# A change to a kernel

A Trainium2 kernel in raw Bass. Each change is traced through the code before it is run; then its result is given, and at the end why.

## The inputs

From the reference program:

~~~python
kernel_name = 'mk_prb_d1_jaxref_r4_88d2cc'
~~~

The reference program's inputs, by name, type and shape:

~~~text
L0_attn_x: float32 [16, 512, 256]
L0_attn_Wq: float32 [256, 256]
L0_attn_Wk: float32 [256, 256]
L0_attn_Wv: float32 [256, 256]
L0_attn_Wo: float32 [256, 256]
L0_attn_qn_w: float32 [16]
L0_attn_kn_w: float32 [16]
L0_ffn_centroids: float32 [8, 256]
L0_ffn_ln_g: float32 [256]
L0_ffn_ln_b: float32 [256]
L0_ffn_w1: float32 [8, 256, 1024]
L0_ffn_b1: float32 [8, 1024]
L0_ffn_w2: float32 [8, 1024, 256]
L0_ffn_b2: float32 [8, 256]
~~~

## The kernel

This version passes the check below. Parts that the changes do not touch are left out, as marked.

~~~python
import numpy as np
import concourse.bass as bass
from concourse import mybir
from contextlib import ExitStack
F32 = mybir.dt.float32
F32R = mybir.dt.float32r
BF16 = mybir.dt.bfloat16
I32 = mybir.dt.int32
U32 = mybir.dt.uint32
ALU = mybir.AluOpType
ACT = mybir.ActivationFunctionType
AX = mybir.AxisListType
B, N, D = 16, 512, 256
H, DH = 16, 16
E, F = 8, 1024
T = B * N
C = T // E
P = 128
NT = T // P
CH = N // P
KD = D // P
NFC = F // P
LN_EPS = 1e-5
# ... lines 24 to 28 left out
CAND = 2 ** BITS - 1
# ... lines 30 to 32 left out
STEPS = HIGH_STEPS + LOW_STEPS
# ... lines 34 to 36 left out
STEP = [UNIT * 2.0 ** (BITS * i) for i in reversed(range(HIGH_STEPS))] + [2.0 ** (BITS * i) for i in reversed(range(LOW_STEPS))]
PRODUCTS = ((0, 0), (0, 1), (1, 0))
HS = 32
PERIODS = 8
RING = 6
XRING = 10
XB = 3
VW = DH + 1
SCORE_FROM = 2
ROUTE = 32
ROUNDS = STEPS + 1
COLS = NT // PERIODS
def build(nc, a, out):
    with ExitStack() as top:
        k = {}
        for name, shape, dt in (("ident", [P, P], F32), ("gain", [P, KD], F32), ("offset", [P, KD], F32),
                                ("order_rows", [P, NT], I32), ("eps_ln", [P, CH], F32), ("half", [P, 2 * CH], F32)):
            k[name] = top.enter_context(nc.sbuf_tensor(name, shape, dt))
# ... lines 55 to 73 stand in the diff
    x_batch = a["x"].rearrange("b (c p) d -> b p c d", p=P)
    out_batch = out.rearrange("(b c p) d -> b p c d", c=CH, p=P)
    parts_dram = nc.dram_tensor("parts", (2, 2, 2, P, N), F32, kind="Internal").ap()
    shift_dram = nc.dram_tensor("shifts", (2, 32, P), F32, kind="Internal").ap()
    with ExitStack() as ctx:
        def sb(name, shape, dt=F32):
# ... lines 80 to 82 left out
        def sem(name):
            return ctx.enter_context(nc.semaphore(name))
        ctx.enter_context(nc.allow_low_precision(reason="counts of at most NT tokens are exact in bfloat16"))
        w = {n: [sb(f"w{n}{i}", [P, KD, D], F32R) for i in range(2)] for n in "qkvo"}
        qk_row = sb("qk_row", [P, 2, DH])
        wq_row = sb("wq_row", [P, DH])
        flag_f = sb("flag_f", [1, 1])
        flag = sb("flag", [1, 1], I32)
        eps_rms = sb("eps_rms", [P, 1])
        cent = sb("cent", [P, KD, E])
        centg = sb("centg", [P, KD, 32])
        oc = sb("oc", [P, E])
        xb = [sb(f"xb{i}", [P, CH, D]) for i in range(XB)]
        st = [sb(f"st{i}", [P, CH, 6]) for i in range(2)]
        mv = [sb(f"mv{i}", [P, CH, 2]) for i in range(2)]
        veps = [sb(f"veps{i}", [P, CH]) for i in range(2)]
        rstd = [sb(f"rstd{i}", [P, CH]) for i in range(2)]
        var2 = [sb(f"var2{i}", [P, CH]) for i in range(2)]
        rstd2 = [sb(f"rstd2{i}", [P, CH]) for i in range(2)]
        xT = [sb(f"xT{i}", [P, KD, N]) for i in range(XRING)]
        sT = sb("sT", [P, CH, 32])
        sm = sb("sm", [P, CH, E])
        xh = [sb(f"xh{i}", [P, KD, N], F32R) for i in range(2)]
        xl = [sb(f"xl{i}", [P, KD, N], F32R) for i in range(2)]
        raw = [sb(f"raw{u}", [P, 2, N]) for u in range(2)]
        sq = sb("sq", [P, 2, N])
        ssq = sb("ssq", [P, 64])
        lg = sb("lg", [P, 64])
        rs = [sb(f"rs{u}", [P, 64]) for u in range(2)]
        full = sb("full", [P, 2, N])
        hi = sb("hi", [P, 2, N], F32R)
        lo = sb("lo", [P, 2, N], F32R)
        stack = {n: [sb(f"st{n}{u}", [P, 4, N], F32R) for u in range(2)] for n in "qk"}
# ... lines 116 to 128 left out
        tokens = sb("tokens", [P, NT])
        ones_h = sb("ones_h", [P, P], BF16)
        below = sb("below", [P, P], BF16)
        cand = sb("cand", [P, STEPS, CAND])
# ... lines 133 to 151 left out
        slot_div = sb("slot_div", [P, NT], I32)
        slot_p = sb("slot_p", [P, NT])
        slot_t = sb("slot_t", [P, NT])
        iota = sb("iota", [P, P])
        S = [ps(f"S{i}", [P, 2, N]) for i in range(2)]
        pv = ps("pv", [P, N])
# ... lines 158 to 170 stand in the diff
        s_out = [sem(f"s_out{i}") for i in range(2)]
        g_mm, g_red, g_neg, g_turn, g_shf, g_shh, g_shl, g_out, g_in = (
            sem(f"g_{n}") for n in ("mm", "red", "neg", "turn", "shf", "shh", "shl", "out", "in"))
        r_split, r_key, r_ge, r_pc, r_cnt, r_dg, r_best, r_ch, r_tie, r_sel, r_rank, r_place, r_last, r_col, r_order = (
            sem(f"r_{n}") for n in ("split", "key", "ge", "pc", "cnt", "dg", "best", "ch", "tie", "sel", "rank", "place", "last",
                                    "col", "order"))
        land = {n: xT[6 + i][:, 0, :].rearrange("p (d f) -> p d f", d=KD) for i, n in enumerate("qkvo")}
        offb = sq[:, 0, 0:KD * P].rearrange("p (d f) -> p d f", d=KD)
        hot_p = [raw[i][:, :, :].rearrange("p n t -> p (n t)").rearrange("p (t q) -> p t q", t=COLS) for i in range(2)]
        hot_t = [sq[:, i, :].rearrange("p (t q) -> p t q", t=COLS) for i in range(2)]
        word = xb[0][:, 0:2, :].rearrange("p c d -> p (c d)").bitcast(I32)
        part = xb[1][:, 0:2, :].rearrange("p c d -> p (c d)").bitcast(I32)
        low = xb[2][:, 0:2, :].rearrange("p c d -> p (c d)").rearrange("p (e t) -> p e t", e=E)
        high_key, low_key = R[:, 5 * NT:6 * NT], R[:, 6 * NT:7 * NT]
        CONSTS = 8
        def load_x(e, m):
# ... lines 187 to 202 stand in the diff
                e.dma_start(stack[n][u][64 * h + DH * r:64 * h + DH * (r + 1), :, :].bitcast(F32),
                            src[h]).then_inc(s_stack[u], 16)
# ... lines 205 to 218 stand in the diff
                e.dma_start(shift_dram[i], sh[i][:, :].bitcast(F32)).then_inc(g_out, 16)
            e.wait_ge(g_out, 32 * (n + 1))
            for i in range(2):
                src = shift_dram[i].rearrange("(p e c) q -> e p (c q)", e=2, c=CH)
                for h in range(2):
                    row = 64 * h + 48 + i
                    e.dma_start(stack["q"][u][row:row + 1, :, :].bitcast(F32), src[h:h + 1]).then_inc(g_in, 16)
# ... lines 226 to 236 stand in the diff
            load_x(e, 2)
            e.wait_ge(c_flag, 2)
# ... lines 239 to 273 stand in the diff
            for d in range(KD):
                for j in range(4):
                    ins = e.matmul(R[32 * j:32 * j + 32, 0:P], centg[:, d, :],
                                   xT[m % XRING][:, d, :].rearrange("p (c q) -> p c q", c=CH)[:, :, 32 * j:32 * j + 32],
                                   start=(d == 0), stop=(d == KD - 1))
            ins.then_inc(s_sc, 1)
        def project_qk(e, nb, i):
            u, n = i // 2, "qk"[i % 2]
            e.wait_ge(s_xl, 2 * nb + 2)
            if i >= 2:
                e.wait_ge(s_raw, 4 * nb + i - 1)
            elif nb >= 3:
                e.wait_ge(s_ao, 2 * (nb - 3) + i + 1)
            elif nb:
                e.wait_ge(s_v, 2 * (nb - 1) + i + 1)
            for j in range(6):
                d, (pw, px) = j // 3, PRODUCTS[j % 3]
                ins = e.matmul(W[i % 2][:, :], w[n][pw][:, d, u * P:(u + 1) * P], (xh, xl)[px][nb % 2][:, d, :],
                               start=(j == 0), stop=(j == 5))
            ins.then_inc(s_proj, 1)
        def project_v(e, nb, i):
            e.wait_ge(s_xl, 2 * nb + 2)
            e.wait_ge(s_raw, 4 * nb + 3 + i)
            for c in range(2):
                at = (2 * i + c) * P
                for j in range(6):
                    d, (px, pw) = j // 3, PRODUCTS[j % 3]
                    ins = e.matmul(W[i][:, c * D:(c + 1) * D], (xh, xl)[px][nb % 2][:, d, at:at + P], w["v"][pw][:, d, :],
                                   start=(j == 0), stop=(j == 5))
            ins.then_inc(s_vp, 1)
        def project_o(e, b, i):
            e.wait_ge(s_onl, 2 * b + 2)
            if b + 2 < B:
                e.wait_ge(s_v, 2 * (b + 2) + i + 1)
# ... lines 308 to 328 left out
        def weigh(e, t):
            b, u, g, c = t // 16, t // 8 % 2, t // 4 % 2, t % 4
            e.wait_ge(s_exp, 2 * t + 2)
            if t % 16 == 0:
                e.wait_ge(s_v, 2 * b + 2)
            if c == 0 and t:
                e.wait_ge(s_oT, t // 4)
            if t == 0:
                e.wait_ge(c_ocs, 1)
# ... lines 338 to 341 left out
        def shift_tensor(e, n, u):
# ... lines 343 to 351 left out
            e.transpose(S[0][0:32, 0, 0:P], mx[:, :, :, :].rearrange("p a b c -> p (a b c)"), k["ident"][:, :]).then_inc(g_turn, 1)
            e.wait_ge(g_shl, n + 1)
            e.wait_ge(g_in, 64 * (n + 1))
        def route_tensor(e, ex, i):
            if i == 0 and ex:
# ... lines 357 to 361 left out
                e.matmul(R[:, 2 * NT:3 * NT], ones_h[:, :], sel[:, :], start=True, stop=True).then_inc(r_rank, 1)
            if ex == E - 1:
                e.matmul(R[:, 3 * NT:4 * NT], below[:, :], sel_last[:, :], start=True, stop=True)
                e.matmul(R[:, 4 * NT:5 * NT], ones_h[:, :], sel_last[:, :], start=True, stop=True).then_inc(r_rank, 1)
            elif i < STEPS:
                e.wait_ge(r_pc, STEPS * ex + i + 1)
                e.matmul(R[:, 0:CAND], ones_h[:, :], part_cnt[:, :], start=True, stop=True).then_inc(r_cnt, 1)
            else:
# ... lines 370 to 372 left out
                e.matmul(R[:, 2 * NT:3 * NT], ones_h[:, :], eq[:, :], start=True, stop=True).then_inc(r_tie, 1)
        def order_tensor(e, i):
            e.wait_ge(r_col, i + 1)
            for t in range(COLS):
                ins = e.matmul(R[:, 0:NT], hot_p[i % 2][:, t, :], hot_t[i % 2][:, t, :],
                               start=(i == 0 and t == 0), stop=(i == PERIODS - 1 and t == COLS - 1))
            ins.then_inc(r_order, 1)
        def tensor_program(e):
            e.wait_ge(c_const, 16 * CONSTS)
            turn_x(e, 0, 0)
            turn_x(e, 0, 1)
# ... lines 384 to 404 stand in the diff
                    at = PERIODS * b + kk
                    if kk % 4 == 0:
                        with e.If(needed > 0):
                            u = kk // 4
                            e.wait_ge(s_stack[u], 192 * (b + 1))
# ... lines 410 to 437 left out
                    if nb == B:
                        order_tensor(e, kk)
            weigh(e, 16 * B - 2)
            weigh(e, 16 * B - 1)
            project_o(e, B - 1, 0)
            project_o(e, B - 1, 1)
        def evict_xT(e, m, d):
            e.wait_ge(s_turn, 2 * m + d + 1)
# ... lines 446 to 451 stand in the diff
            if n:
                e.wait_ge(s_rs, n)
# ... lines 454 to 460 stand in the diff
            if b:
                e.wait_ge(s_out[i], 16 * b)
            e.activation(ao[i][:, :, :].rearrange("p c d -> p (c d)"), W[i][:, :], ACT.Copy).then_inc(s_ao, 1)
        def put_out(e, b, i):
            e.wait_ge(s_ao, 2 * b + i + 1)
            e.dma_start(out_batch[b][:, 2 * i:2 * i + 2, :], ao[i][:, :, :]).then_inc(s_out[i], 16)
        def softmax(e, n):
            e.wait_ge(s_qk, n + 1)
            if n >= RING:
# ... lines 470 to 488 stand in the diff
                nb = b + 1
                for kk in range(PERIODS):
                    at = PERIODS * b + kk
                    if scored(at - 2) is not None:
                        evict_xT(e, scored(at - 2), 0)
                    if scored(at - 3) is not None:
                        evict_xT(e, scored(at - 3), 1)
                        if scored(at - 3) + XB < B:
# ... lines 497 to 508 left out
            for i in range(2):
                evict_o(e, B - 1, i)
                put_out(e, B - 1, i)
        def moments(e, m):
            e.wait_ge(s_x[m % XB], 16 * (m // XB + 1))
            if m >= 2:
                e.wait_ge(s_mv, m - 1)
            for c in range(CH):
# ... lines 517 to 540 stand in the diff
                            ALU.mult).then_inc(s_sm, 1)
            e.wait_ge(s_sm, m + 1)
            e.tensor_tensor(scores[:, :, CH * m:CH * (m + 1)].rearrange("p e c -> p c e"), sm[:, :, :],
                            oc[:, :].unsqueeze(1).broadcast_to([P, CH, E]), ALU.add).then_inc(s_score, 1)
        def turn_raw(e, nb, i):
# ... lines 546 to 552 stand in the diff
            e.wait_ge(s_sq, 2 * n + 2)
# ... lines 554 to 565 stand in the diff
                e.wait_ge(s_pv, 16 * (nb - 1))
            e.tensor_copy(v[nb % 2][:, 2 * i:2 * i + 2, :, 0:DH],
                          W[i][:, :].rearrange("p (c h d) -> p c h d", c=2, h=H)).then_inc(s_v, 1)
        def denominators(e, b, q):
            n = 4 * b + q
# ... lines 571 to 573 left out
            e.transpose(oT[n % 2][:, :, :].rearrange("p r w -> p (r w)"), pv[:, :]).then_inc(s_oT, 1)
            e.wait_ge(s_oT, n + 1)
            e.reciprocal(rden[n % 2][:, :], oT[n % 2][:, :, DH]).then_inc(s_rden, 1)
# ... lines 577 to 582 left out
        def shift_vector(e, n):
# ... lines 584 to 588 left out
            e.tensor_scalar(mx[:, :, :, :], mx[:, :, :, :], -1.0, None, ALU.mult).then_inc(g_neg, 1)
# ... lines 590 to 594 left out
            e.tensor_tensor(sh[1][:, :], shf[:, :], sh[0][:, :].bitcast(F32), ALU.subtract).then_inc(g_shl, 1)
        def split_scores(e):
            words = scores[:, :, :].rearrange("p e t -> p (e t)")
            e.wait_ge(s_score, B)
# ... lines 599 to 602 left out
            e.tensor_scalar(part, word, LOW_BITS, None, ALU.arith_shift_right).then_inc(r_split, 1)
            e.wait_ge(r_split, 3)
            e.tensor_scalar(words, part, UNIT, None, ALU.mult).then_inc(r_split, 1)
# ... lines 606 to 608 left out
        def ask(e, ex, i):
            n = STEPS * ex + i
            if i == 0:
# ... lines 612 to 615 left out
                e.scalar_tensor_tensor(high_key, taken[:, :], TAKEN, scores[:, ex, :], ALU.mult, ALU.add).then_inc(r_key, 1)
                e.memset(best[:, :], START).then_inc(r_key, 1)
                e.wait_ge(r_key, 4 * ex + 2)
            elif i == HIGH_STEPS:
                e.wait_ge(r_best, n)
                e.scalar_tensor_tensor(low_key, high_key, best[:, 0:1], low[:, ex, :], ALU.subtract, ALU.add).then_inc(r_key, 1)
# ... lines 622 to 627 left out
            e.scalar_tensor_tensor(ge[:, :, :], key.unsqueeze(1).broadcast_to([P, CAND, NT]), best[:, 0:1],
                                   cand[:, i, :].unsqueeze(2).broadcast_to([P, CAND, NT]), ALU.subtract, ALU.is_ge).then_inc(r_ge, 1)
            e.wait_ge(r_ge, n + 1)
            e.tensor_reduce(part_cnt[:, :], ge[:, :, :], AX.X, ALU.add).then_inc(r_pc, 1)
        def answer(e, ex, i):
            n = STEPS * ex + i
            e.wait_ge(r_cnt, n + 1)
            e.tensor_scalar(gem[:, :], R[:, 0:CAND], float(C), None, ALU.is_ge, ALU.add, accum_out=digit[:, :]).then_inc(r_dg, 1)
            e.wait_ge(r_dg, n + 1)
            e.scalar_tensor_tensor(best[:, :], digit[:, :], STEP[i], best[:, :], ALU.mult, ALU.add).then_inc(r_best, 1)
        def choose(e, ex):
# ... lines 639 to 643 left out
            e.tensor_reduce(gt_cnt[:, :], gt[:, :], AX.X, ALU.add).then_inc(r_ch, 1)
        def choose_ties(e, ex):
            e.wait_ge(r_tie, ex + 1)
            e.tensor_scalar(need[:, :], R[:, 0:1], -1.0, float(C), ALU.mult, ALU.add).then_inc(r_place, 1)
            e.tensor_tensor_scan(csum[:, 1:1 + NT], R[:, 2 * NT:3 * NT], zero[:, :], 0.0, ALU.add, ALU.add).then_inc(r_place, 1)
            e.wait_ge(r_place, 8 * ex + 2)
            e.tensor_tensor(rank[:, :], R[:, NT:2 * NT], csum[:, 0:NT], ALU.add).then_inc(r_place, 1)
            e.wait_ge(r_place, 8 * ex + 3)
            e.scalar_tensor_tensor(tie[:, :], rank[:, :], need[:, 0:1], eq[:, :], ALU.is_lt, ALU.mult).then_inc(r_place, 1)
            e.wait_ge(r_place, 8 * ex + 4)
            e.tensor_tensor(sel[:, :], gt[:, :], tie[:, :], ALU.add).then_inc(r_sel, 1)
            e.wait_ge(r_sel, 2 * ex + 1)
            e.tensor_tensor(taken[:, :], taken[:, :], sel[:, :], ALU.add).then_inc(r_sel, 1)
        def place(e, ex):
# ... lines 658 to 662 left out
            e.tensor_tensor_scan(csum[:, 1:1 + NT], R[:, 2 * NT:3 * NT], zero[:, :], 0.0, ALU.add, ALU.add).then_inc(r_place, 1)
            e.wait_ge(r_place, n + 1)
            e.tensor_tensor(rank[:, :], R[:, NT:2 * NT], csum[:, 0:NT], ALU.add).then_inc(r_place, 1)
            e.wait_ge(r_place, n + 2)
            e.scalar_tensor_tensor(rank[:, :], rank[:, :], float(C * ex), sel[:, :], ALU.add, ALU.mult).then_inc(r_place, 1)
            e.wait_ge(r_place, n + 3)
            e.tensor_tensor(slot[:, :], slot[:, :], rank[:, :], ALU.add).then_inc(r_place, 1)
        def rest(e):
            e.wait_ge(r_sel, 2 * (E - 1))
            e.tensor_scalar(sel_last[:, :], taken[:, :], -1.0, 1.0, ALU.mult, ALU.add).then_inc(r_last, 1)
        def place_rest(e):
            e.wait_ge(r_rank, E)
            e.wait_ge(r_place, 8 * (E - 1))
            e.tensor_tensor_scan(csum[:, 1:1 + NT], R[:, 4 * NT:5 * NT], zero[:, :], 0.0, ALU.add, ALU.add).then_inc(r_last, 1)
            e.wait_ge(r_last, 2)
            e.tensor_tensor(rank_last[:, :], R[:, 3 * NT:4 * NT], csum[:, 0:NT], ALU.add).then_inc(r_last, 1)
            e.wait_ge(r_last, 3)
            e.scalar_tensor_tensor(rank_last[:, :], rank_last[:, :], float(C * (E - 1)), sel_last[:, :], ALU.add, ALU.mult).then_inc(r_last, 1)
            e.wait_ge(r_last, 4)
            e.tensor_tensor(slot_i[:, :], slot[:, :], rank_last[:, :], ALU.add).then_inc(r_last, 1)
# ... lines 683 to 689 left out
        def order_columns(e, i):
# ... lines 691 to 694 left out
            for j in range(COLS):
                t = COLS * i + j
                e.tensor_scalar(hot_p[i % 2][:, j, :], iota[:, :], slot_p[:, t:t + 1], None, ALU.is_equal)
                ins = e.tensor_scalar(hot_t[i % 2][:, j, :], iota[:, 0:NT], slot_t[:, t:t + 1], tokens[:, t:t + 1],
                                      ALU.is_equal, ALU.mult)
            ins.then_inc(r_col, 1)
        def keep_order(e):
            e.wait_ge(r_order, PERIODS)
# ... lines 703 to 747 stand in the diff
                    at = PERIODS * b + kk
                    if kk % 4 == 0:
                        with e.If(needed > 0):
                            shift_vector(e, 2 * b + kk // 4)
                    ex, i = routed(at)
                    if at == ROUTE:
                        split_scores(e)
                    if ex is not None and i == 0 and ex:
# ... lines 756 to 769 left out
                    if nb == B:
                        order_columns(e, kk)
                    for m in (nb, nb + 1):
                        for i in range(4):
                            if m < B and qk_at(m, i) + 1 == at:
                                turn_raw(e, m, i)
                    if scored(at) is not None:
# ... lines 777 to 782 stand in the diff
                        if nb < B and squares_at(nb, u) == at:
                            sum_squares(e, nb, u)
                    for i in range(2):
                        if nb < B and v_at(nb, i) + 1 == at:
                            copy_v(e, nb, i)
                    if b and kk == 1:
                        turn_o(e, b - 1, 1)
                    if kk == 5:
                        turn_o(e, b, 0)
                    if b and kk == 0:
                        denominators(e, b - 1, 3)
                    if kk in (2, 4, 6):
# ... lines 795 to 829 stand in the diff
            u, n = i // 2, i % 2
            e.wait_ge(s_raw, 4 * nb + i + 1)
            if 2 * nb + u:
                e.wait_ge(s_ssq, 2 * nb + u)
            e.tensor_tensor(sq[:, n, :], raw[u][:, n, :], raw[u][:, n, :], ALU.mult).then_inc(s_sq, 1)
        def scale_qk(e, nb, u):
# ... lines 836 to 855 stand in the diff
            e.wait_ge(s_rden, n + 1)
            if n >= 2:
                e.wait_ge(s_on, n // 2)
            e.tensor_tensor(otok[:, :, DH * g:DH * (g + 1)], oT[n % 2][:, :, 0:DH],
                            rden[n % 2][:, :].unsqueeze(2).broadcast_to([P, 16, DH]), ALU.mult).then_inc(s_otok, 1)
        def split_o(e, b, u):
# ... lines 862 to 864 left out
                e.wait_ge(s_wo, 2 * b)
            e.tensor_copy(onh[:, u, :], onf[:, :]).then_inc(s_onh, 1)
            e.wait_ge(s_onh, n + 1)
            e.tensor_tensor(onl[:, u, :], onf[:, :], onh[:, u, :].bitcast(F32), ALU.subtract).then_inc(s_onl, 1)
        def gpsimd_program(e):
# ... lines 870 to 876 stand in the diff
                            base=-1, pattern=[[1, P]], channel_multiplier=-1).then_inc(c_below, 1)
            for i in range(2):
# ... lines 879 to 902 stand in the diff
                                square(e, m, i)
                    if b and kk == 0:
                        divide(e, b - 1, 3)
                        split_o(e, b - 1, 0)
                    for u in range(2):
                        if nb < B and squares_at(nb, u) + 1 == at:
# ... lines 909 to 928 left out
def experts(nc, a, out, k):
# ... lines 930 to 933 left out
    with ExitStack() as ctx:
        def sb(name, shape, dt=F32):
            return ctx.enter_context(nc.sbuf_tensor(name, shape, dt))
        def sem(name):
            return ctx.enter_context(nc.semaphore(name))
# ... lines 939 to 953 left out
        mv = [sb(f"e_mv{u}", [P, CH, 2]) for u in range(2)]
# ... lines 955 to 965 left out
        f_const, f_one = sem("f_const"), sem("f_one")
        f_w1, f_w2, f_w1h, f_w1l, f_w2h, f_w2l = (sem(f"f_{n}") for n in ("w1", "w2", "w1h", "w1l", "w2h", "w2l"))
        f_b2 = [sem(f"f_b2{i}") for i in range(2)]
        f_g = [sem(f"f_g{u}") for u in range(2)]
        f_bn, f_mv, f_std, f_zs, f_zv, f_turn, f_nf, f_nh, f_nl, f_base = (
            sem(f"f_{n}") for n in ("bn", "mv", "std", "zs", "zv", "turn", "nf", "nh", "nl", "base"))
        f_up, f_act, f_hh, f_hv, f_hl, f_dn, f_y = (sem(f"f_{n}") for n in ("up", "act", "hh", "hv", "hl", "dn", "y"))
        f_out = [sem(f"f_out{u}") for u in range(2)]
# ... lines 974 to 981 left out
        def load_b2(e, ex):
            if ex >= 2:
                e.wait_ge(f_base, 4 * (2 * (ex - 2) + 1) + 4)
            e.dma_start(b2[ex % 2][:, :], a["b2"][ex:ex + 1].broadcast_to([P, D])).then_inc(f_b2[ex % 2], 16)
# ... lines 986 to 996 left out
        def turn(e, n, d):
# ... lines 998 to 1046 left out
        def piece(t, name, i):
            if name == "w1":
                half = F // 2
                return t[:, i // 2, i % 2 * half:(i % 2 + 1) * half]
            return t[:, 2 * i:2 * i + 2, :]
        def round_w1(e, ex, i):
# ... lines 1053 to 1056 left out
            e.activation(piece(w1[0], "w1", i), piece(w1raw, "w1", i), ACT.Copy).then_inc(f_w1h, 1)
        def round_w2(e, ex, i):
# ... lines 1059 to 1062 left out
            e.activation(piece(w2[0], "w2", i), piece(w2raw, "w2", i), ACT.Copy).then_inc(f_w2h, 1)
# ... lines 1064 to 1071 left out
        def affine(e, n, d):
# ... lines 1073 to 1075 left out
            e.activation(nf[:, d, :], turned[d][:, :], ACT.Identity, bias=k["offset"][:, d:d + 1],
                         scale=k["gain"][:, d:d + 1]).then_inc(f_nf, 1)
        def gelu(e, n, fc):
# ... lines 1079 to 1084 left out
            if fc % 2:
# ... lines 1086 to 1088 left out
                e.activation(hid[0][:, fc, :], act[fc % UP][:, :], ACT.Copy).then_inc(f_hh, 1)
# ... lines 1090 to 1112 left out
        def split_w1(e, ex, i):
            e.wait_ge(f_w1h, SPLITS * ex + i + 1)
            e.tensor_tensor(piece(w1[1], "w1", i), piece(w1raw, "w1", i), piece(w1[0], "w1", i).bitcast(F32),
                            ALU.subtract).then_inc(f_w1l, 1)
# ... lines 1117 to 1120 left out
        def moments(e, n, c):
            if c == 0:
                e.wait_ge(f_g[n % 2], 16 * CH * (n // 2 + 1))
                if n:
                    e.wait_ge(f_mv, n)
            ins = e.bn_stats(st[:, c, :], g[n % 2][:, c, :])
            if c == CH - 1:
                ins.then_inc(f_bn, 1)
# ... lines 1129 to 1234 left out
            e.tensor_tensor(va[u][:, 0, :], mv[u][:, :, 1], k["eps_ln"][:, :], ALU.add).then_inc(f_std, 1)
            e.wait_ge(f_std, i + 1)
            e.tensor_tensor(va[u][:, 1, :], va[u][:, 0, :], k["eps_ln"][:, :], ALU.mult).then_inc(f_std, 1)
# ... lines 1238 to 1268 left out
def kernel(**inputs):
# ... lines 1270 to 1274 left out
    cand = np.array([[(c + 1) * s for c in range(CAND)] for s in STEP], np.float32)
# ... lines 1276 to 1302 left out
~~~

## The check

Each version is built for the chip and then run in the instruction-level simulator with its race detector on. The run must end, and the outputs must be finite and agree with the reference within bounds. A version can fail by a data race, a semaphore race, a deadlock, NaN or inf, wrong values, a read of memory that it has not written, or a refusal by the build. The simulator fills memory that was never written with NaN and refuses most reads of bytes that still belong to an earlier tile.

## Change 1, to the kernel above

~~~diff
--- before.py
+++ after.py
@@ -55,19 +55,18 @@
         attention_and_routing(nc, a, out, k)
         experts(nc, a, out, k)
 def scored(at):
-    m = SCORE_FROM + at // 2
-    return m if at >= 0 and at % 2 == 0 and m < B else None
+    if at == 2 * (B - SCORE_FROM):
+        return B - 1
+    return SCORE_FROM + at // 2 if at in range(0, 2 * (B - 1 - SCORE_FROM), 2) else None
 def routed(at):
     ex, i = divmod(at - ROUTE, ROUNDS)
     return (ex, i) if 0 <= ex < E else (None, None)
 def qk_at(nb, i):
-    if nb == 1:
-        return i
     return PERIODS * (nb - 2) + 6 + i if i < 2 else PERIODS * (nb - 1) + i - 2
 def v_at(nb, i):
-    return 4 + i if nb == 1 else PERIODS * (nb - 1) + 2 + i
+    return PERIODS * (nb - 1) + 2 + i
 def squares_at(nb, u):
-    return qk_at(nb, 1) + 2 if u == 0 else PERIODS * (nb - 1) + 5
+    return PERIODS * (nb - 1) + (1, 5)[u]
 def back_at(nb, u):
     return squares_at(nb, u) + 2
 def attention_and_routing(nc, a, out, k):
@@ -158,13 +157,15 @@
         W = [ps(f"W{i}", [P, N]) for i in range(2)]
         R = ps("R", [P, N])
         c_w = {n: sem(f"c_load_{n}") for n in "qkvo"}
-        c_const, c_hi, c_lo, c_wq, c_flag, c_gain, c_offb, c_oc, c_ocs, c_dve, c_pool, c_below = (
-            sem(f"c_{n}") for n in ("const", "hi", "lo", "wq", "flag", "gain", "offb", "oc", "ocs", "dve", "pool", "below"))
+        c_const, c_hi, c_lo, c_wq, c_flag, c_gain, c_offb, c_oc, c_ocs, c_dve, c_pool, c_below, c_pv = (
+            sem(f"c_{n}") for n in ("const", "hi", "lo", "wq", "flag", "gain", "offb", "oc", "ocs", "dve", "pool", "below", "pv"))
+        c_xh = [sem(f"c_xh{m}") for m in range(2)]
         s_x = [sem(f"s_x{i}") for i in range(XB)]
-        s_bn, s_mv, s_ln, s_xn, s_turn, s_xT, s_sc, s_sT, s_sm, s_score, s_xh, s_xl = (
-            sem(f"s_{n}") for n in ("bn", "mv", "ln", "xn", "turn", "xT", "sc", "sT", "sm", "score", "xh", "xl"))
-        s_proj, s_raw, s_sq, s_ssq, s_lg, s_rs, s_rk, s_rq, s_full, s_hi, s_lo, s_hi_out, s_lo_out = (
-            sem(f"s_{n}") for n in ("proj", "raw", "sq", "ssq", "lg", "rs", "rk", "rq", "full", "hi", "lo", "hi_out", "lo_out"))
+        s_bn, s_mv, s_ve, s_rstd, s_v2, s_rstd2, s_xn, s_turn, s_xT, s_sc, s_sT, s_sm, s_score, s_xh, s_xl = (
+            sem(f"s_{n}") for n in ("bn", "mv", "ve", "rstd", "v2", "rstd2", "xn", "turn", "xT", "sc", "sT", "sm", "score", "xh", "xl"))
+        s_proj, s_raw, s_sq, s_ssq, s_lg, s_rs, s_rk, s_rsq, s_rq, s_full, s_hi, s_lo = (
+            sem(f"s_{n}") for n in ("proj", "raw", "sq", "ssq", "lg", "rs", "rk", "rsq", "rq", "full", "hi", "lo"))
+        s_part = {(n, part): sem(f"s_part_{n}_{part}") for n in "qk" for part in ("hi", "lo")}
         s_stack = [sem(f"s_stack{u}") for u in range(2)]
         s_vp, s_v, s_qk, s_exp, s_pv, s_oT, s_rden, s_otok, s_on, s_onh, s_onl, s_wo, s_ao = (
             sem(f"s_{n}") for n in ("vp", "v", "qk", "exp", "pv", "oT", "rden", "otok", "on", "onh", "onl", "wo", "ao"))
@@ -187,16 +188,18 @@
             if m >= XB:
                 e.wait_ge(s_turn, 2 * (m - XB) + 2)
             e.dma_start(xb[m % XB][:, :, :], x_batch[m]).then_inc(s_x[m % XB], 16)
-        def put_hi(e, nb, u):
-            e.wait_ge(s_hi, 2 * nb + u + 1)
-            if nb:
+        def put_part(e, nb, u, n, part):
+            i = "qk".index(n)
+            done = 2 * (2 * nb + u) + (1 if n == "k" else 2)
+            e.wait_ge(s_hi if part == "hi" else s_lo, done)
+            if nb and part == "hi" and n == "k":
                 e.wait_ge(s_stack[u], 192 * nb)
-            for i in range(2):
-                e.dma_start(parts_dram[u, i, 0], hi[:, i, :].bitcast(F32)).then_inc(s_hi_out, 16)
-        def put_lo(e, nb, u):
-            e.wait_ge(s_lo, 2 * (2 * nb + u + 1))
-            for i in range(2):
-                e.dma_start(parts_dram[u, i, 1], lo[:, i, :].bitcast(F32)).then_inc(s_lo_out, 16)
+            e.dma_start(parts_dram[u, i, ("hi", "lo").index(part)],
+                        (hi if part == "hi" else lo)[:, i, :].bitcast(F32)).then_inc(s_part[n, part], 16)
+        def put_parts(e, nb, u):
+            for n in "kq":
+                put_part(e, nb, u, n, "hi")
+                put_part(e, nb, u, n, "lo")
         def stack_rows(e, u, n, part, r):
             src = parts_dram[u, "qk".index(n), part].rearrange("(p e d) n -> e d p n", e=2, d=DH)
             for h in range(2):
@@ -205,14 +208,17 @@
         def get_stack(e, nb, u):
             if nb:
                 e.wait_ge(s_qk, HS * (nb - 1) + 16 * u + 16)
-            e.wait_ge(s_hi_out, 32 * (2 * nb + u + 1))
+            half = 16 * (2 * nb + u + 1)
+            e.wait_ge(s_part["k", "hi"], half)
+            stack_rows(e, u, "k", 0, 0)
+            stack_rows(e, u, "k", 0, 2)
+            e.wait_ge(s_part["k", "lo"], half)
+            stack_rows(e, u, "k", 1, 1)
+            e.wait_ge(s_part["q", "hi"], half)
             stack_rows(e, u, "q", 0, 0)
-            stack_rows(e, u, "k", 0, 0)
             stack_rows(e, u, "q", 0, 1)
-            stack_rows(e, u, "k", 0, 2)
-            e.wait_ge(s_lo_out, 32 * (2 * nb + u + 1))
+            e.wait_ge(s_part["q", "lo"], half)
             stack_rows(e, u, "q", 1, 2)
-            stack_rows(e, u, "k", 1, 1)
         def shift_sync(e, n, u):
             e.wait_ge(g_shl, n + 1)
             for i in range(2):
@@ -226,11 +232,9 @@
             e.wait_ge(g_in, 64 * (n + 1))
         def sync_program(e):
             load_x(e, 0)
-            for n in "qkv":
-                e.dma_start(land[n], a[f"w{n}"]).then_inc(c_w[n], 16)
-            for dst, src in ((k["ident"][:, :], a["ident"]), (qk_row[:, :, :], a["qk_row"]), (cent[:, :, :], a["centroids"]),
-                             (k["gain"][:, :], a["ln_g"]), (k["offset"][:, :], a["ln_b"]), (tokens[:, :], a["tokens"]),
-                             (cand[:, :, :], a["cand"]), (iota[:, :], a["iota"])):
+            for dst, src in ((k["ident"][:, :], a["ident"]), (cent[:, :, :], a["centroids"]),
+                             (k["gain"][:, :], a["ln_g"]), (k["offset"][:, :], a["ln_b"]), (qk_row[:, :, :], a["qk_row"]),
+                             (tokens[:, :], a["tokens"]), (cand[:, :, :], a["cand"]), (iota[:, :], a["iota"])):
                 e.dma_start(dst, src).then_inc(c_const, 16)
             load_x(e, 1)
             e.dma_start(land["o"], a["wo"]).then_inc(c_w["o"], 16)
@@ -239,35 +243,37 @@
             needed = e.value_load(flag[0:1, 0:1], min_val=0, max_val=1)
             e.wait_ge(c_pool, 1)
             e.wait_ge(c_dve, 1)
-            for u in range(2):
-                put_hi(e, 0, u)
-                put_lo(e, 0, u)
-                if u == 0:
-                    get_stack(e, 0, 0)
+            put_parts(e, 0, 0)
+            get_stack(e, 0, 0)
+            put_parts(e, 0, 1)
             for b in range(B):
                 nb = b + 1
                 with e.If(needed > 0):
                     shift_sync(e, 2 * b, 0)
                 if b:
-                    put_hi(e, b, 1)
-                    put_lo(e, b, 1)
+                    put_parts(e, b, 1)
                 get_stack(e, b, 1)
                 with e.If(needed > 0):
                     shift_sync(e, 2 * b + 1, 1)
                 if nb < B:
-                    put_hi(e, nb, 0)
-                    put_lo(e, nb, 0)
+                    put_parts(e, nb, 0)
                     get_stack(e, nb, 0)
             for i in range(2):
                 e.wait_ge(s_out[i], 16 * B)
         def turn_x(e, m, d):
             e.wait_ge(s_xn, m + 1)
-            if d:
+            if m < 2:
+                if d == 0 and m:
+                    e.wait_ge(s_sT, 1)
+                if d and m:
+                    e.wait_ge(s_v, 1)
+            elif d:
                 e.wait_ge(s_xT, 2 * m + 1)
-            elif m:
+            else:
                 e.wait_ge(s_sT, m)
+            to = W[0] if d and m < 2 else R
             for c in range(CH):
-                ins = e.transpose(R[:, c * P:(c + 1) * P], xb[m % XB][:, c, d * P:(d + 1) * P], k["ident"][:, :])
+                ins = e.transpose(to[:, c * P:(c + 1) * P], xb[m % XB][:, c, d * P:(d + 1) * P], k["ident"][:, :])
             ins.then_inc(s_turn, 1)
         def score_x(e, m):
             e.wait_ge(s_xT, 2 * m + 2)
@@ -384,21 +390,26 @@
             e.wait_ge(c_gain, 2)
             score_x(e, 0)
             e.wait_ge(c_offb, 1)
+            e.wait_ge(c_pv, 1)
             for d in range(KD):
                 ins = e.matmul(pv[:, 0:E], offb[:, d, :], cent[:, d, :], start=(d == 0), stop=(d == KD - 1))
             ins.then_inc(c_oc, 1)
+            e.wait_ge(c_hi, 2)
+            e.wait_ge(c_lo, 2)
+            for i in range(4):
+                project_qk(e, 0, i)
             e.wait_ge(c_hi, 4)
             e.wait_ge(c_lo, 4)
+            project_v(e, 0, 0)
+            project_v(e, 0, 1)
+            turn_x(e, 1, 0)
+            turn_x(e, 1, 1)
+            score_x(e, 1)
+            project_qk(e, 1, 0)
+            project_qk(e, 1, 1)
             e.wait_ge(c_pool, 1)
             e.wait_ge(c_dve, 1)
             needed = e.value_load(flag[0:1, 0:1], min_val=0, max_val=1)
-            for i in range(4):
-                project_qk(e, 0, i)
-            turn_x(e, 1, 0)
-            turn_x(e, 1, 1)
-            project_v(e, 0, 0)
-            project_v(e, 0, 1)
-            score_x(e, 1)
             for b in range(B):
                 nb = b + 1
                 for kk in range(PERIODS):
@@ -446,6 +457,10 @@
             if m >= XRING:
                 e.wait_ge(s_xl, 2 * (m - XRING) + 2)
             e.activation(xT[m % XRING][:, d, :], R[:, :], ACT.Copy).then_inc(s_xT, 1)
+        def round_first(e, m):
+            e.wait_ge(s_turn, 2 * m + 1)
+            e.activation(xT[m][:, 0, :], R[:, :], ACT.Copy).then_inc(s_xT, 1)
+            e.activation(xh[m][:, 0, :], R[:, :], ACT.Copy).then_inc(c_xh[m], 1)
         def inverse_rms(e, nb, u):
             n = 2 * nb + u
             e.wait_ge(s_ssq, n + 1)
@@ -454,7 +469,7 @@
             e.activation(lg[:, :], ssq[:, :], ACT.Ln, bias=eps_rms[:, 0:1], scale=1.0 / DH).then_inc(s_lg, 1)
             e.wait_ge(s_lg, n + 1)
             if nb:
-                e.wait_ge(s_rk, 2 * (n - 1))
+                e.wait_ge(s_rsq, n - 1)
             e.activation(rs[u][:, :], lg[:, :], ACT.Exp, scale=-0.5).then_inc(s_rs, 1)
         def evict_o(e, b, i):
             e.wait_ge(s_wo, 2 * b + i + 1)
@@ -470,19 +485,21 @@
                 e.wait_ge(s_pv, (n - RING) // 2 + 1)
             e.activation(prob[n % RING][:, :, :], S[n % 2][:, :, :], ACT.Exp).then_inc(s_exp, 1)
         def scalar_program(e):
+            for n in "qkv":
+                e.dma_start(land[n], a[f"w{n}"]).then_inc(c_w[n], 16)
             e.preload_act_table_set("natural_log_exp_and_others")
             for i, n in enumerate("qkv"):
                 e.wait_ge(c_w[n], 16)
                 e.activation(w[n][0][:, :, :], land[n], ACT.Copy).then_inc(c_hi, 1)
-            evict_xT(e, 0, 0)
-            evict_xT(e, 0, 1)
+            round_first(e, 0)
             e.wait_ge(c_w["o"], 16)
             e.activation(w["o"][0][:, :, :], land["o"], ACT.Copy).then_inc(c_hi, 1)
+            e.wait_ge(s_turn, 2)
             load_x(e, 3)
             e.wait_ge(c_dve, 1)
             inverse_rms(e, 0, 0)
-            evict_xT(e, 1, 0)
-            evict_xT(e, 1, 1)
+            round_first(e, 1)
+            e.wait_ge(s_turn, 4)
             load_x(e, 4)
             inverse_rms(e, 0, 1)
             for b in range(B):
@@ -517,24 +534,43 @@
                 ins = e.bn_stats(st[m % 2][:, c, :], xb[m % XB][:, c, :])
             ins.then_inc(s_bn, 1)
             e.wait_ge(s_bn, m + 1)
-            if m >= 2:
-                e.wait_ge(s_ln, 6 * (m - 1))
             for c in range(CH):
                 ins = e.bn_aggr(mv[m % 2][:, c, :], st[m % 2][:, c, :])
             ins.then_inc(s_mv, 1)
+            e.wait_ge(s_mv, m + 1)
+            if m >= 2:
+                e.wait_ge(s_rstd, m - 1)
+            e.tensor_scalar(veps[m % 2][:, :], mv[m % 2][:, :, 1], LN_EPS, None, ALU.add).then_inc(s_ve, 1)
         def norm_x(e, m):
-            e.wait_ge(s_ln, 6 * m + 2)
+            e.wait_ge(s_rstd, m + 1)
             for c in range(CH):
                 ins = e.tensor_scalar(xb[m % XB][:, c, :], xb[m % XB][:, c, :], mv[m % 2][:, c, 0:1], rstd[m % 2][:, c:c + 1],
                                       ALU.subtract, ALU.mult)
             ins.then_inc(s_xn, 1)
+        def second_variance(e, m):
+            i, n = m % 2, 3 * m
+            if m >= 2:
+                e.wait_ge(s_rstd2, m - 1)
+            e.tensor_tensor(var2[i][:, :], rstd[i][:, :], rstd[i][:, :], ALU.mult).then_inc(s_v2, 1)
+            e.wait_ge(s_v2, n + 1)
+            e.tensor_tensor(var2[i][:, :], var2[i][:, :], mv[i][:, :, 1], ALU.mult).then_inc(s_v2, 1)
+            e.wait_ge(s_v2, n + 2)
+            e.tensor_scalar(var2[i][:, :], var2[i][:, :], LN_EPS, None, ALU.add).then_inc(s_v2, 1)
+        def split_first(e, m):
+            e.wait_ge(s_turn, 2 * m + 2)
+            e.tensor_copy(xT[m][:, 1, :], W[0][:, :]).then_inc(s_xT, 1)
+            e.tensor_copy(xh[m][:, 1, :], W[0][:, :]).then_inc(c_xh[m], 1)
+            e.wait_ge(s_xT, 2 * m + 2)
+            e.wait_ge(c_xh[m], 2)
+            for d in range(KD):
+                e.tensor_tensor(xl[m][:, d, :], xT[m][:, d, :], xh[m][:, d, :].bitcast(F32), ALU.subtract).then_inc(s_xl, 1)
         def keep_score(e, m):
             e.wait_ge(s_sc, m + 1)
             if m:
                 e.wait_ge(s_sm, m)
             e.transpose(sT[:, :, :].rearrange("p c e -> p (c e)"), R[:, 0:P]).then_inc(s_sT, 1)
             e.wait_ge(s_sT, m + 1)
-            e.wait_ge(s_ln, 6 * m + 6)
+            e.wait_ge(s_rstd2, m + 1)
             if m:
                 e.wait_ge(s_score, m)
             e.tensor_tensor(sm[:, :, :], sT[:, :, 0:E], rstd2[m % 2][:, :].unsqueeze(2).broadcast_to([P, CH, E]),
@@ -546,7 +582,7 @@
             u, n = i // 2, i % 2
             e.wait_ge(s_proj, 4 * nb + i + 1)
             if nb:
-                e.wait_ge(s_full, 2 * nb + u - 1)
+                e.wait_ge(s_full, 2 * (2 * (nb - 1) + u) + 2)
             e.transpose(raw[u][:, n, :], W[n][:, :]).then_inc(s_raw, 1)
         def sum_squares(e, nb, u):
             n = 2 * nb + u
@@ -554,12 +590,16 @@
             if n:
                 e.wait_ge(s_lg, n)
             e.tensor_reduce(ssq[:, :], sq[:, :, :].rearrange("p n (r d) -> p (n r) d", d=DH), AX.X, ALU.add).then_inc(s_ssq, 1)
-        def turn_back(e, nb, u):
-            n = 2 * nb + u
-            e.wait_ge(s_rq, n + 1)
-            if n:
-                e.wait_ge(s_lo, 2 * n)
-            e.transpose(full[:, :, :].rearrange("p n t -> p (n t)"), raw[u][:, :, :].rearrange("p n t -> p (n t)")).then_inc(s_full, 1)
+        def turn_back(e, nb, u, n):
+            done = 2 * nb + u
+            if n == "k":
+                e.wait_ge(s_rk, done + 1)
+            else:
+                e.wait_ge(s_rq, done + 1)
+            if done:
+                e.wait_ge(s_lo, 2 * (done - 1) + (1 if n == "k" else 2))
+            i = "qk".index(n)
+            e.transpose(full[:, i, :], raw[u][:, i, :]).then_inc(s_full, 1)
         def copy_v(e, nb, i):
             e.wait_ge(s_vp, 2 * nb + i + 1)
             if nb >= 2:
@@ -703,45 +743,55 @@
             e.tensor_copy(k["order_rows"][:, :], R[:, 0:NT])
         def vector_program(e):
             moments(e, 0)
+            for i, n in enumerate("qk"):
+                e.wait_ge(c_hi, i + 1)
+                e.tensor_tensor(w[n][1][:, :, :], land[n], w[n][0][:, :, :].bitcast(F32), ALU.subtract).then_inc(c_lo, 1)
             norm_x(e, 0)
             e.wait_ge(c_const, 16 * CONSTS)
             e.memset(centg[:, :, :], 0.0).then_inc(c_gain, 1)
-            e.memset(pv[:, :], 0.0)
             e.tensor_copy(offb, k["offset"][:, :].unsqueeze(2).broadcast_to([P, KD, P])).then_inc(c_offb, 1)
             e.wait_ge(c_gain, 1)
             e.tensor_tensor(centg[:, :, 0:E], cent[:, :, :], k["gain"][:, :].unsqueeze(2).broadcast_to([P, KD, E]),
                             ALU.mult).then_inc(c_gain, 1)
+            e.memset(pv[:, :], 0.0).then_inc(c_pv, 1)
+            split_first(e, 0)
             e.scalar_tensor_tensor(wq_row[:, :], qk_row[:, 0, :], SCALE, qk_row[:, 1, :], ALU.mult, ALU.mult).then_inc(c_wq, 1)
             e.wait_ge(c_wq, 1)
             e.tensor_reduce(flag_f[:, :], wq_row[0:1, :], AX.X, ALU.max, apply_absolute_value=True).then_inc(c_flag, 1)
             e.wait_ge(c_flag, 1)
             e.tensor_scalar(flag[:, :], flag_f[:, :], SAFE_BOUND / DH, None, ALU.is_gt).then_inc(c_flag, 1)
-            for i, n in enumerate("qkvo"):
-                e.wait_ge(c_hi, i + 1)
-                e.tensor_tensor(w[n][1][:, :, :], land[n], w[n][0][:, :, :].bitcast(F32), ALU.subtract).then_inc(c_lo, 1)
             for t, val in ((eps_rms, RMS_EPS), (slot, 0.0), (taken, 0.0), (csum, 0.0), (zero, 0.0), (ones_h, 1.0)):
                 e.memset(t[:, :], val)
-            for u in range(2):
-                ins = e.memset(stack["q"][u][:, :, :].bitcast(F32), 0.0)
-            ins.then_inc(c_dve, 1)
+            turn_raw(e, 0, 0)
+            e.memset(stack["q"][0][:, :, :].bitcast(F32), 0.0)
+            turn_raw(e, 0, 1)
+            e.memset(stack["q"][1][:, :, :].bitcast(F32), 0.0).then_inc(c_dve, 1)
+            sum_squares(e, 0, 0)
+            second_variance(e, 0)
+            turn_raw(e, 0, 2)
+            turn_raw(e, 0, 3)
+            for i, n in enumerate("vo"):
+                e.wait_ge(c_hi, i + 3)
+                e.tensor_tensor(w[n][1][:, :, :], land[n], w[n][0][:, :, :].bitcast(F32), ALU.subtract).then_inc(c_lo, 1)
+            turn_back(e, 0, 0, "k")
             e.wait_ge(c_oc, 1)
             e.tensor_copy(oc[:, :], pv[:, 0:E]).then_inc(c_ocs, 1)
+            moments(e, 1)
+            turn_back(e, 0, 0, "q")
             e.wait_ge(c_ocs, 1)
+            keep_score(e, 0)
+            copy_v(e, 0, 0)
+            copy_v(e, 0, 1)
+            norm_x(e, 1)
+            split_first(e, 1)
             e.wait_ge(c_flag, 2)
             needed = e.value_load(flag[0:1, 0:1], min_val=0, max_val=1)
-            keep_score(e, 0)
-            moments(e, 1)
-            norm_x(e, 1)
-            for i in range(4):
-                turn_raw(e, 0, i)
-                if i == 2:
-                    sum_squares(e, 0, 0)
-            turn_back(e, 0, 0)
+            second_variance(e, 1)
             sum_squares(e, 0, 1)
-            copy_v(e, 0, 0)
-            turn_back(e, 0, 1)
-            copy_v(e, 0, 1)
+            turn_raw(e, 1, 0)
             keep_score(e, 1)
+            turn_back(e, 0, 1, "k")
+            turn_back(e, 0, 1, "q")
             for b in range(B):
                 nb = b + 1
                 for kk in range(PERIODS):
@@ -777,6 +827,7 @@
                         moments(e, scored(at))
                     if scored(at - 1) is not None:
                         norm_x(e, scored(at - 1))
+                        second_variance(e, scored(at - 1))
                     if scored(at - 3) is not None:
                         keep_score(e, scored(at - 3))
                     for u in range(2):
@@ -795,35 +846,28 @@
                         denominators(e, b, kk // 2 - 1)
                     for u in range(2):
                         if nb < B and back_at(nb, u) == at:
-                            turn_back(e, nb, u)
+                            turn_back(e, nb, u, "k")
+                            turn_back(e, nb, u, "q")
             denominators(e, B - 1, 3)
             turn_o(e, B - 1, 1)
             keep_order(e)
-        def inverse_std(e, m):
-            i, n = m % 2, 6 * m
-            e.wait_ge(s_mv, m + 1)
+        def first_power(e, m):
+            e.wait_ge(s_ve, m + 1)
+            if m >= 2:
+                e.wait_ge(s_v2, 3 * (m - 1))
+            e.tensor_tensor(rstd[m % 2][:, :], veps[m % 2][:, :], k["half"][:, 0:CH], ALU.pow).then_inc(s_rstd, 1)
+        def second_power(e, m):
+            e.wait_ge(s_v2, 3 * m + 3)
             if m >= 2:
                 e.wait_ge(s_sm, m - 1)
-            e.tensor_tensor(veps[i][:, :], mv[i][:, :, 1], k["eps_ln"][:, :], ALU.add).then_inc(s_ln, 1)
-            e.wait_ge(s_ln, n + 1)
-            if m >= 2:
-                e.wait_ge(s_xn, m - 1)
-            e.tensor_tensor(rstd[i][:, :], veps[i][:, :], k["half"][:, 0:CH], ALU.pow).then_inc(s_ln, 1)
-            e.wait_ge(s_ln, n + 2)
-            e.tensor_tensor(var2[i][:, :], rstd[i][:, :], rstd[i][:, :], ALU.mult).then_inc(s_ln, 1)
-            e.wait_ge(s_ln, n + 3)
-            e.tensor_tensor(var2[i][:, :], var2[i][:, :], mv[i][:, :, 1], ALU.mult).then_inc(s_ln, 1)
-            e.wait_ge(s_ln, n + 4)
-            e.tensor_tensor(var2[i][:, :], var2[i][:, :], k["eps_ln"][:, :], ALU.add).then_inc(s_ln, 1)
-            e.wait_ge(s_ln, n + 5)
-            e.tensor_tensor(rstd2[i][:, :], var2[i][:, :], k["half"][:, 0:CH], ALU.pow).then_inc(s_ln, 1)
+            e.tensor_tensor(rstd2[m % 2][:, :], var2[m % 2][:, :], k["half"][:, 0:CH], ALU.pow).then_inc(s_rstd2, 1)
         def split_x(e, nb):
             src, i = xT[nb % XRING], nb % 2
             e.wait_ge(s_xT, 2 * nb + 2)
             if nb >= 2:
                 e.wait_ge(s_vp, 2 * (nb - 1))
             e.tensor_copy(xh[i][:, :, :], src[:, :, :]).then_inc(s_xh, 1)
-            e.wait_ge(s_xh, nb + 1)
+            e.wait_ge(s_xh, nb - 1)
             for d in range(KD):
                 e.tensor_tensor(xl[i][:, d, :], src[:, d, :], xh[i][:, d, :].bitcast(F32), ALU.subtract).then_inc(s_xl, 1)
         def square(e, nb, i):
@@ -836,20 +880,21 @@
             n = 2 * nb + u
             q, kk = (raw[u][:, i, :].rearrange("p (r d) -> p r d", d=DH) for i in range(2))
             e.wait_ge(s_rs, n + 1)
-            e.tensor_tensor(q, q, rs[u][:, 0:32].unsqueeze(2).broadcast_to([P, 32, DH]), ALU.mult).then_inc(s_rk, 1)
             e.tensor_tensor(kk, kk, rs[u][:, 32:64].unsqueeze(2).broadcast_to([P, 32, DH]), ALU.mult).then_inc(s_rk, 1)
-            e.wait_ge(s_rk, 2 * n + 1)
+            e.tensor_tensor(q, q, rs[u][:, 0:32].unsqueeze(2).broadcast_to([P, 32, DH]), ALU.mult).then_inc(s_rsq, 1)
+            e.wait_ge(s_rsq, n + 1)
             e.tensor_tensor(q, q, wq_row[:, :].unsqueeze(1).broadcast_to([P, 32, DH]), ALU.mult).then_inc(s_rq, 1)
         def split_qk(e, nb, u):
-            n = 2 * nb + u
-            e.wait_ge(s_full, n + 1)
-            if n:
-                e.wait_ge(s_hi_out, 32 * n)
-            e.tensor_copy(hi[:, :, :], full[:, :, :]).then_inc(s_hi, 1)
-            e.wait_ge(s_hi, n + 1)
-            if n:
-                e.wait_ge(s_lo_out, 32 * n)
-            for i in range(2):
+            half = 2 * nb + u
+            for i, n in ((1, "k"), (0, "q")):
+                done = 2 * half + 2 - i
+                e.wait_ge(s_full, done)
+                if half:
+                    e.wait_ge(s_part[n, "hi"], 16 * half)
+                e.tensor_copy(hi[:, i, :], full[:, i, :]).then_inc(s_hi, 1)
+                e.wait_ge(s_hi, done)
+                if half:
+                    e.wait_ge(s_part[n, "lo"], 16 * half)
                 e.tensor_tensor(lo[:, i, :], full[:, i, :], hi[:, i, :].bitcast(F32), ALU.subtract).then_inc(s_lo, 1)
         def divide(e, b, q):
             n, g = 4 * b + q, q % 2
@@ -870,7 +915,7 @@
             e.memset(k["eps_ln"][:, :], LN_EPS)
             e.memset(k["half"][:, :], -0.5).then_inc(c_below, 1)
             e.wait_ge(c_below, 1)
-            inverse_std(e, 0)
+            first_power(e, 0)
             e.memset(below[:, :], 1.0).then_inc(c_below, 1)
             e.wait_ge(c_below, 2)
             e.affine_select(out=below[:, :], in_=below[:, :], compare_op=ALU.is_ge, fill=0.0,
@@ -879,24 +924,27 @@
                 e.memset(v[i][:, :, :, :], 1.0)
                 ins = e.memset(stack["k"][i][:, :, :].bitcast(F32), 1.0)
             ins.then_inc(c_pool, 1)
-            split_x(e, 0)
-            inverse_std(e, 1)
             e.wait_ge(c_wq, 1)
             square(e, 0, 0)
             square(e, 0, 1)
             scale_qk(e, 0, 0)
+            split_qk(e, 0, 0)
+            first_power(e, 1)
+            second_power(e, 0)
             square(e, 0, 2)
             square(e, 0, 3)
-            split_qk(e, 0, 0)
+            second_power(e, 1)
             scale_qk(e, 0, 1)
+            square(e, 1, 0)
             split_qk(e, 0, 1)
-            split_x(e, 1)
             for b in range(B):
                 nb = b + 1
                 for kk in range(PERIODS):
                     at = PERIODS * b + kk
                     if scored(at) is not None:
-                        inverse_std(e, scored(at))
+                        first_power(e, scored(at))
+                    if scored(at - 1) is not None:
+                        second_power(e, scored(at - 1))
                     for m in (nb, nb + 1):
                         for i in range(4):
                             if m < B and qk_at(m, i) + 1 == at:
~~~

### Trace

1. The diff, in order.
- `scored` / `qk_at` / `v_at` / `squares_at`: the schedule indices; nb = 1 loses its special case.
- Semaphores: adds `c_pv`, `c_xh[2]`, `s_ve`, `s_rstd`, `s_v2`, `s_rstd2`, `s_rsq`, `s_part`; drops `s_ln`, `s_hi_out`, `s_lo_out`.
- `put_part`, `get_stack`: DRAM `parts`, buffers `hi`, `lo`, `stack`.
- `sync_program`: q, k, v weight loads move to the Scalar queue; constants reordered.
- `turn_x`: for m < 2, half d = 1 goes to bank `W[0]` instead of `R`.
- Tensor prologue reordered; project_qk(1,0) and (1,1) added.
- `round_first` (Scalar): reads `R` twice, writes `xT[m]` and `xh[m]`.
- `moments`, `second_variance`, `split_first`: `veps`, `var2`, `W[0]`, `xl`.
- `turn_raw`, `turn_back`: `raw`, `full`, per half.
- Vector prologue reordered.
- `first_power`, `second_power`, `split_x`, `scale_qk`, `split_qk`, Pool prologue.

2. Schedule functions. The old `scored` gave m = 2 + at//2 for even at while m < 16, so at = 0..26. The new one takes range(0, 26, 2), giving m = 2..14, and at = 28 gives 15. Only the last batch moves, from 26 to 28. For nb = 1, `qk_at(1, 0)` = -2 and `qk_at(1, 1)` = -1, so both projections fall before the loop, where the tensor prologue now issues them. `turn_raw` for i = 1 falls at 0, and i = 0 is called in the vector prologue. Consistent.

3. Constants and weights. Sync still issues eight `c_const` loads: ident, cent, gain, offset, qk_row, tokens, cand, iota. `CONSTS = 8` agrees. Each weight has its own `c_w`, so moving queues changes no count.

4. `split_x` now has `e.wait_ge(s_xh, nb - 1)`. Does it still wait for its own copy? The prologue calls for nb = 0 and 1 are gone, and `split_first` increments `c_xh`, not `s_xh`. The first call, nb = 2, raises `s_xh` to 1 and waits for 1; nb = 15 raises it to 14 and waits for 14. It closes.

5. Bank `W[0]` as transpose target. m = 0: turn_x(0,1) writes it, and split_first(0) reads it twice on Vector. project_qk(0,0) overwrites it after `e.wait_ge(s_xl, 2 * nb + 2)`, that is 2. Those increments come from Vector subtractions behind `e.wait_ge(s_xT, 2 * m + 2)` and `e.wait_ge(c_xh[m], 2)`, so both reads have completed. m = 1: `e.wait_ge(s_v, 1)` covers copy_v(0,0), the last reader of project_v's `W[0]`. project_qk(1,0) then waits `s_xl` >= 4. `W[0]` closes.

6. Bank `R` for m = 0. turn_x(0,0) writes all of `R`. Scalar's `round_first(0)` waits `s_turn` >= 1 and issues two reads: the `xT[m][:, 0, :]` copy incrementing `s_xT`, then `e.activation(xh[m][:, 0, :], R[:, :], ACT.Copy).then_inc(c_xh[m], 1)`.

The next writer of `R` is score_x(0), into `R[32 * j:32 * j + 32, 0:P]`. What orders it after the second read? Its one wait is `e.wait_ge(s_xT, 2 * m + 2)`, value 2. The two increments that make 2 are Scalar's first activation and Vector's `e.tensor_copy(xT[m][:, 1, :], W[0][:, :]).then_inc(s_xT, 1)`. Neither follows the `xh` activation. Vector's wait on `c_xh[m]` comes after its `s_xT` increment, so it carries nothing into that count.

7. Other orderings for that pair. Before score_x(0), Tensor waits on `c_const`, `s_xn` >= 1 (twice, in the two turns) and `c_gain` >= 2. `c_gain` comes from Vector before split_first(0). Vector's own earlier waits there are `c_hi` >= 2 and constants, met by Scalar's weight roundings ahead of `round_first`. Nothing waits on the `xh[0]` activation's `c_xh[0]` increment until after the point that releases score_x(0).

Scalar being FIFO orders the two activations with each other, not with Tensor. The pair is a ScalarE read and a TensorE write of the same bank, partitions and columns 0..127, with no edge between. The Trainium skill's PSUM page says such an access pair in one bank and quadrant is not arbitrated and must be guarded by a semaphore.

8. The same for m = 1. turn_x(1,0) fills `R`, and Scalar's round_first(1) reads it twice. score_x(1) waits `s_xT` >= 4, which again needs only the first Scalar activation and Vector's first copy. turn_x(1,1)'s `s_v` >= 1 concerns copy_v(0,0). The second `R` read is again unordered with score_x(1). For m >= 2, `evict_xT` does a single read of `R` per half, with its own increment, so the loop is sound there.

9. Does the prologue deadlock before this? Vector reaches norm_x(0) after c_hi 1 and 2, which Scalar gives from the q and k loads it issued itself. first_power(0) on Pool needs `s_ve` 1 from moments(0). Turns follow, then round_first(0) after c_hi 3, then split_first(0). No cycle up to score_x(0).

Further on, turn_raw(0,0) needs project_qk(0,0), with c_hi and c_lo at 2. scale_qk(0,0) needs `s_rs` 1, behind `c_dve`, which Vector gives after turn_raw(0,1). turn_back(0,0,"q") needs `s_rq`; split_qk then frees Pool for first_power(1), whose `s_ve` 2 was set by moments(1). keep_score(0) needs second_power(0), next on Pool. square(1,0) needs `s_raw` 5, which Vector issues before turn_back(0,1,"k"). No cycle.

10. Remaining places. `offb` lies in `sq[:, 0]`; square(0,0) waits for `s_raw` 1, which follows project_qk(0,0), behind the pv matmuls in Tensor order. `full` is guarded per half by `s_lo`: turn_back(0,1,"k") waits 1 and "q" waits 2, matching the k-then-q increments in `split_qk`. `hi` and `lo` wait on `s_part[n, part]` >= 16 * half, each with its own semaphore. `rs[u]` reuse now waits `s_rsq` >= n - 1, and that multiply follows the k multiply on Pool. No further definite fault.

11. Weighing. The one firm fault is the unordered pair on `R`: the second activation of `round_first(0)` against the matmuls of `score_x(0)`, repeated for m = 1. The missing edge is there on every schedule; whether the accesses overlap in time depends on how long Vector takes to reach split_first, but an ordering-based race detector needs no overlap. It lies early in the prologue, ahead of anything that could disturb values. The forecast is a data race on PSUM bank `R`.

Verdict before the run: it fails with a data race (chance of passing: 10 in 100).

### Result

The version failed with a data race.

~~~text
PsumBankConflict: PSUM bank conflict (core 0): PE WRITE(R) and the earlier Activation READ(R) both use PSUM bank 7, partitions 0-31, and nothing orders them: the earlier instruction is Activation instruction #8 and engine PE is only synchronized with Activation instructions through #7.
Prior Instruction I-8093 : ACT Activation out=[dt.float32r@xh0_set:[[1024, 128], [1, 512]]] in=[dt.float32@R_set:[[512, 128], [1, 512]], 0, 1, 0] func=ActivationFunctionType.Copy  update:S[c_xh0]++1
Current Instruction I-1337 :  PE Matmult wait:S[s_xT]>=2 out=[dt.float32@R_set:[[512, 32], [1, 128]]] in=[dt.float32@xT0_set:[[1024, 128], [128, 4], [1, 32]], dt.float32@centg_set:[[64, 128], [1, 32]]] start_tensor_calc=True stop_tensor_calc=False tile_size=(128, 32) tile_position=(0, 0) 
~~~

## Trying a fix

Step 6 found this pair: PE instruction I-1337 waits `s_xT` >= 2, while Activation #8, I-8093, still reads `R` and updates only `c_xh0`. Step 8 gives the m = 1 twin. `score_x` must also wait for `c_xh[m]`, which has both first-batch copies.

~~~diff
--- before.py
+++ after.py
@@ -277,4 +277,6 @@
             ins.then_inc(s_turn, 1)
         def score_x(e, m):
+            if m < 2:
+                e.wait_ge(c_xh[m], 2)
             e.wait_ge(s_xT, 2 * m + 2)
             for d in range(KD):
~~~

Each `c_xh[m]` receives exactly two increments, one from Scalar and one from Vector, so a wait for 2 puts both reads of `R` before the score matmuls. Neither increment needs `score_x(m)`: `split_first(1)` follows `keep_score(0)`, which needs only `score_x(0)`, so no cycle forms. The later batches keep their single read. The main risk is a second fault in the reordered prologue or in left-out loop lines, which the early race would have hidden. Chance of passing: 80 in 100.

The patched version passed the check.

The passing run confirms that the added wait orders both Scalar reads of `R` before `score_x`, though it was not run on a chip. The patch cures the fault and keeps the whole change; it gives up starting `score_x` before Vector's second `W[0]` copy. Exchanging the increments of the two activations in `round_first`, so that the second one raises `s_xT`, was another way; it was not run. The forecast's "which needs only `score_x(0)`" is false: `keep_score(0)` also waits for `s_rstd2`, without a cycle.

## Why change 1 failed

The deciding rule is on the Trainium skill's PSUM page: accesses by two engines to one bank and quadrant need a semaphore between them. In the earlier kernel `score_x` had the same wait, but `evict_xT` read `R` once per half and that read itself incremented `s_xT`; `xh` was made by Pool from `xT`.

The page reports a collision error and wrong read data, so a run on a chip could give wrong values whenever the two overlap; whether they do overlap in time was not measured.

The trace in hindsight. Step 6 decided it, step 7 checked the other waits, and step 8 found the same gap at m = 1, which the repair also covers by `if m < 2:`.

Step 7 has a false line: "Vector's own earlier waits there are `c_hi` >= 2 and constants". Vector also waits on `s_x[0]`, `s_bn`, `s_mv`, `s_rstd` and `c_gain` >= 1 there. None of them follows the second Scalar read, so the finding stands.

The message names the pair for m = 0. The patched version passes, which settles in the simulator the doubts closed in steps 4, 5, 9 and 10.

To carry over. When a change adds a second access to a PSUM bank under a new semaphore, check that another engine's next access to the same bank and quadrant is ordered after it, by that semaphore or through another wait, since the old count may be reached by the first access and another engine alone.
